# A change to a kernel

A Trainium2 kernel in raw Bass. Each change is traced through the code before it is run; then its result is given, and at the end why.

## The inputs

From the reference program:

~~~python
kernel_name = 'mk_seq_postln_d2_jaxref_r8_7d7fcf'
~~~

The reference program's inputs, by name, type and shape:

~~~text
L0_attn_x: float32 [8, 256, 128]
L0_attn_Wq: float32 [128, 128]
L0_attn_bq: float32 [128]
L0_attn_Wk: float32 [128, 128]
L0_attn_bk: float32 [128]
L0_attn_Wv: float32 [128, 128]
L0_attn_bv: float32 [128]
L0_attn_Wo: float32 [128, 128]
L0_attn_bo: float32 [128]
L0_ffn_Ws: float32 [128, 8]
L0_ffn_bs: float32 [8]
L0_ffn_W1: float32 [8, 128, 512]
L0_ffn_b1: float32 [8, 512]
L0_ffn_W2: float32 [8, 512, 128]
L0_ffn_b2: float32 [8, 128]
L1_attn_Wq: float32 [128, 128]
L1_attn_bq: float32 [128]
L1_attn_Wl: float32 [128, 32]
L1_attn_bl: float32 [32]
L1_attn_Wk: float32 [32, 128]
L1_attn_bk: float32 [128]
L1_attn_Wv: float32 [32, 128]
L1_attn_bv: float32 [128]
L1_attn_Wo: float32 [128, 128]
L1_attn_bo: float32 [128]
L1_ffn_keys: float32 [16, 128]
L1_ffn_w1: float32 [16, 512, 128]
L1_ffn_b1: float32 [16, 512]
L1_ffn_w2: float32 [16, 128, 512]
L1_ffn_b2: float32 [16, 128]
L1_ffn_rw: float32 [16, 128]
L1_ffn_rb: float32 [16]
~~~

## The kernel

This version passes the check below. Parts that the changes do not touch are left out, as marked.

~~~python
from contextlib import ExitStack
import numpy as np
import concourse.bass as bass
from concourse import mybir
F32 = mybir.dt.float32
F16 = mybir.dt.float16
BF16 = mybir.dt.bfloat16
I32 = mybir.dt.int32
ALU = mybir.AluOpType
ACT = mybir.ActivationFunctionType
AX = mybir.AxisListType
P = 128
TOK = 2048
NT = TOK // P
L = 256
NB = TOK // L
H = 16
HD = 8
HP = 32
NJ = H // 4
NROW = 3 * HD
MUNIT = 64.0
SCALE = float(np.float32(1.0) / np.sqrt(np.float32(HD)))
EPS = 1e-5
E0, E1 = 8, 16
F = 512
NF = F // P
CAP = TOK // E0
TOPK = 4
LAT = 32
CH = 512
NCH = TOK // CH
NBITS = 30
def soft_units(u):
    return {2: [0], 3: [1], 4: [2], 5: [3], 6: [4], 7: [5, 6], 8: [7], 9: [8], 10: [9], 11: [10, 11],
            12: [12], 13: [13], 14: [14], 15: [15]}.get(u, [])
def program(nc, d):
    ctx = ExitStack()
    with ctx:
        def sb(name, shape, dt=F32):
            return ctx.enter_context(nc.sbuf_tensor(name, shape, dt))
        def sem(name):
            return ctx.enter_context(nc.semaphore(name))
# ... lines 44 to 46 left out
        ones_b = sb("ones_b", [P, P], BF16)
        ones = sb("ones", [P, P])
# ... lines 49 to 51 left out
        wqkv0 = sb("wqkv0", [P, 3 * P])
        braw = sb("braw", [3, 4 * P])
        bsplit = sb("bsplit", [3, 4 * P], BF16)
# ... lines 55 to 58 left out
        XB = sb("XB", [P, NT, P])
        wq1 = sb("wq1", [P, P])
        wl1 = sb("wl1", [P, LAT])
        bl1 = sb("bl1", [LAT, 1])
        wkv1 = sb("wkv1", [LAT + 1, 2 * P])
# ... lines 64 to 73 left out
        X = sb("X", [P, NT, P])
        XT = sb("XT", [P, TOK])
        Y = sb("Y", [P, NT, P])
# ... lines 77 to 80 left out
        xr = sb("xr", [P, 2, L])
        latT = sb("latT", [LAT + 1, L])
        qk = sb("qk", [P, 2, 2 * P])
        vraw = sb("vraw", [P, 2, P])
        rt1 = sb("rt1", [P, 2, 2 * P])
        rt2 = sb("rt2", [P, 2, 2 * P])
        aug = [sb(f"aug{i}", [P, 2, 2 * H, HP], F16) for i in range(2)]
        vaug = [sb(f"vaug{i}", [P, 2, H, HP]) for i in range(2)]
        QT = [sb(f"QT{i}", [P, NJ, L], F16) for i in range(2)]
        KC = sb("KC", [P, NJ, L], F16)
        KB = [sb(f"KB{i}", [P, NJ, 4, L], F16) for i in range(2)]
        QT2 = sb("QT2", [P, NJ, L], F16)
        mx = sb("mx", [P, 2, H])
        mneg = sb("mneg", [P, 2, H])
        prob = sb("prob", [P, 8, 2, L])
        OT = sb("OT", [P, 2, 2, L])
# ... lines 97 to 122 left out
        bank = [ctx.enter_context(nc.psum_tensor(f"bank{i}", [P, 512], F32)) for i in range(8)]
        half = [b[:, :].bitcast(F16) for b in bank]
        S1B, STB, OTB, M5, M6, M7 = (0, 1), (2, 3), 4, 5, 6, 7
# ... lines 126 to 129 left out
        xr_ready = [sem("xr_ready0"), sem("xr_ready1")]
        lat_done = sem("lat_done")
        lat_ready = sem("lat_ready")
        proj_done = sem("proj_done")
        qkv_ready = sem("qkv_ready")
        rope_step = sem("rope_step")
        split_step = sem("split_step")
        aug_ready = sem("aug_ready")
        vaug_ready = sem("vaug_ready")
        tq_done = sem("tq_done")
        tq_ready = sem("tq_ready")
        tk_done = sem("tk_done")
        tk_ready = sem("tk_ready")
        kb_ready = sem("kb_ready")
        bias_step = sem("bias_step")
        xb_ready = sem("xb_ready")
        s1_done = sem("s1_done")
# ... lines 147 to 149 left out
        tq2_done = sem("tq2_done")
        tq2_ready = sem("tq2_ready")
        st_done = sem("st_done")
# ... lines 153 to 157 left out
        on_ready = sem("on_ready")
# ... lines 159 to 161 left out
        y_ready = sem("y_ready")
# ... lines 163 to 192 left out
        N_CONST, N_WEIGHT = 6, 17
# ... lines 194 to 219 left out
            def batch_in(lay, b, slot):
                g = b + NB * lay
                if not (isinstance(b, int) and g < 2):
                    sp.wait_ge(proj_done, 2 * (g - 1))
                sp.dma_start(xr[:, slot, :], XT[:, bass.ds(b * L, L)]).then_inc(xr_ready[slot], 16)
            def batches_in(lay):
                batch_in(lay, 0, 0)
                batch_in(lay, 1, 1)
                with sp.Fori(1, NB // 2) as bh:
                    batch_in(lay, 2 * bh, 0)
                    batch_in(lay, 2 * bh + 1, 1)
# ... lines 231 to 251 left out
        def _(pool):
# ... lines 253 to 263 left out
            def build_aug(lay, b, par):
                g = b + NB * lay
                first = isinstance(b, int) and g < 2
                pool.wait_ge(qkv_ready, 2 * g + 2)
                src = qk
                v4 = lambda t: t[:, :, :].rearrange("p t (h x) -> p t h x", x=HD)
                if lay == 0:
                    n = 2 * P // HD
                    cos = ropec[:, :, :].unsqueeze(2).to_broadcast([P, 2, n, HD])
                    sin = ropes[:, :, :].unsqueeze(2).to_broadcast([P, 2, n, HD])
                    hh = HD // 2
                    for t in range(2):
                        nc.gpsimd.tensor_tensor(v4(rt1)[:, t], v4(qk)[:, t], cos[:, t], ALU.mult).then_inc(rope_step, 1)
                        nc.gpsimd.tensor_tensor(v4(rt2)[:, t, :, 0:hh], v4(qk)[:, t, :, hh:HD], sin[:, t, :, 0:hh],
                                                ALU.mult).then_inc(rope_step, 1)
                        nc.gpsimd.tensor_tensor(v4(rt2)[:, t, :, hh:HD], v4(qk)[:, t, :, 0:hh], sin[:, t, :, hh:HD],
                                                ALU.mult).then_inc(rope_step, 1)
                    pool.wait_ge(rope_step, 7 * g + 6)
                    nc.gpsimd.tensor_tensor(rt1[:, :, :], rt1[:, :, :], rt2[:, :, :], ALU.add).then_inc(rope_step, 1)
                    pool.wait_ge(rope_step, 7 * g + 7)
                    src = rt1
                if not first:
                    pool.wait_ge(tq2_done, g - 1)
                A = aug[par]
                s4 = v4(src)
                one = ones[:, 0:HD].unsqueeze(1).unsqueeze(1).to_broadcast([P, H, 2, HD])
                for t in range(2):
                    qin = s4[:, t, 0:H, :].unsqueeze(2).to_broadcast([P, H, 2, HD])
                    kin = s4[:, t, H:2 * H, :].unsqueeze(2).to_broadcast([P, H, 2, HD])
                    qout = A[:, t, 0:H, 0:2 * HD].rearrange("p h (r x) -> p h r x", x=HD)
                    kout = A[:, t, H:2 * H, 0:4 * HD].rearrange("p h (r y) -> p h r y", r=2)[:, :, :, 0:HD]
                    nc.gpsimd.tensor_tensor(qout, qin, one, ALU.mult).then_inc(split_step, 1)
                    nc.gpsimd.tensor_tensor(kout, kin, one, ALU.mult).then_inc(split_step, 1)
                nc.gpsimd.memset(A[:, :, 0:H, NROW:NROW + 2], 0.0)
                pool.wait_ge(split_step, 4 * g + 4)
                for t in range(2):
                    nc.gpsimd.tensor_tensor(A[:, t, 0:H, 2 * HD:3 * HD], s4[:, t, 0:H, :], A[:, t, 0:H, 0:HD],
                                            ALU.subtract)
                    last = nc.gpsimd.tensor_tensor(A[:, t, H:2 * H, HD:2 * HD], s4[:, t, H:2 * H, :],
                                                   A[:, t, H:2 * H, 0:HD], ALU.subtract)
                last.then_inc(aug_ready, 1)
            def spread_keys(lay, b, par, pair):
                g = b + NB * lay
                pool.wait_ge(tk_ready, 2 * g + pair + 1)
                if not (isinstance(b, int) and g < 2):
                    pool.wait_ge(st_done, 16 * (g - 2) + 8 * pair + 8)
                js = slice(2 * pair, 2 * pair + 2)
                one = ones[0:HP, 0:1].unsqueeze(1).to_broadcast([HP, 2, L])
                nc.gpsimd.tensor_tensor(KB[par][0:HP, js, 0, :], KC[0:HP, js, :], one, ALU.mult)
                for q in range(1, 4):
                    rows = slice(HP * q, HP * q + HP)
                    src = KC[rows, js, :].bitcast(I32)
                    last = nc.gpsimd.tensor_copy(KB[par][rows, js, q, :].bitcast(I32), src)
                last.then_inc(kb_ready, 1)
                pool.wait_ge(kb_ready, 2 * g + pair + 1)
            def build_vaug(lay, b, par):
                g = b + NB * lay
                if not (isinstance(b, int) and g < 2):
                    pool.wait_ge(av_done, 4 * (g - 1))
                v = vraw[:, :, :].rearrange("p t (h x) -> p t h x", x=HD)
                one = ones[:, 0:HD].unsqueeze(1).unsqueeze(1).to_broadcast([P, 2, H, HD])
                nc.gpsimd.tensor_tensor(vaug[par][:, :, :, 0:HD], v, one, ALU.mult).then_inc(vaug_ready, 1)
            def pool_iteration(lay, i, par):
                nxt = 1 - par
                build_aug(lay, i + 1, nxt)
                spread_keys(lay, i + 1, nxt, 0)
                spread_keys(lay, i + 1, nxt, 1)
                build_vaug(lay, i + 1, nxt)
            pool.wait_ge(consts_in, 16 * N_CONST)
            pool.wait_ge(x_in, 32)
            pool.wait_ge(weights_in, 16 * N_WEIGHT)
            for lay in range(2):
                if lay == 1:
                    pool.wait_ge(xn_ready, 2 * NT)
                nc.gpsimd.tensor_tensor(XB[:, :, :], X[:, :, :], bo[lay][:, :].unsqueeze(1).to_broadcast([P, NT, P]),
                                        ALU.add).then_inc(xb_ready, 1)
                build_aug(lay, 0, 0)
                spread_keys(lay, 0, 0, 0)
                spread_keys(lay, 0, 0, 1)
                build_vaug(lay, 0, 0)
                pool_iteration(lay, 0, 0)
                pool_iteration(lay, 1, 1)
# ... lines 346 to 349 left out
                pool_iteration(lay, NB - 2, 0)
            pool.wait_ge(xn_ready, 3 * NT)
            nc.gpsimd.tensor_tensor(xsq[:, :, :], X[:, :, :], X[:, :, :], ALU.mult).then_inc(xsq_ready, 1)
        @block.tensor
        def _(pe):
            def s1(lay, i, par, u):
                g = i + NB * lay
                qt, j, qp = u // 8, (u % 8) // 2, u % 2
                if u == 0:
                    pe.wait_ge(tq_ready, g + 1)
                if u in (0, 4):
                    pe.wait_ge(kb_ready, 2 * g + u // 4 + 1)
                if not (isinstance(i, int) and g == 0 and u < 2):
                    pe.wait_ge(s1_used, 16 * g + u - 1)
                nc.tensor.matmul(bank[S1B[u % 2]][:, :], QT[par][:, j, P * qt:P * qt + P],
                                 KB[par][:, j, 2 * qp:2 * qp + 2, :], start=True, stop=True).then_inc(s1_done, 1)
            def st(lay, b, par, v):
                g = b + NB * lay
                j, q = v // 4, v % 4
                if v == 0:
                    pe.wait_ge(tq2_ready, g + 1)
                if not (isinstance(b, int) and g == 0 and v < 2):
                    pe.wait_ge(exp_done, 16 * g + v - 1)
                for kt in range(2):
                    last = nc.tensor.matmul(bank[STB[v % 2]][:, L * kt:L * kt + L],
                                            KB[par][:, j, q, P * kt:P * kt + P], QT2[:, j, :],
                                            start=True, stop=True)
                last.then_inc(st_done, 1)
            def av(lay, b, par, j):
                g = b + NB * lay
                if j == 0:
                    pe.wait_ge(vaug_ready, g + 1)
                if j == 0 and not (isinstance(b, int) and g == 0):
                    pe.wait_ge(ot_ready, 2 * g)
                if j == 2:
                    pe.wait_ge(ot_ready, 2 * g + 1)
                pe.wait_ge(exp_done, 16 * g + 4 * j + 4)
                for kt in range(2):
                    for q in range(4):
                        last = nc.tensor.matmul(bank[OTB][HP * q:HP * q + HP, L * (j % 2):L * (j % 2) + L],
                                                vaug[par][:, kt, 4 * j + q, :], prob[:, (4 * j + q) % 8, kt, :],
                                                start=(kt == 0), stop=(kt == 1))
                last.then_inc(av_done, 1)
            def bt(lay, b, pair):
                g = b + NB * lay
                pe.wait_ge(ot_ready, 2 * g + pair + 1)
                for t in range(2):
                    for jj in range(2):
                        at = P * (2 * t + jj)
                        last = nc.tensor.transpose(bank[M7][:, at:at + P], OT[:, pair, jj, P * t:P * t + P], ident[:, :])
                last.then_inc(bt_done, 1)
            def pe_iteration(lay, i, par, mx_on, soft_on, front_on, tail_on):
                g = i + NB * lay
                nxt = 1 - par
                for u in range(16):
                    if mx_on:
                        s1(lay, i, par, u)
                    if u == 0 and tail_on:
                        pe.wait_ge(on_ready, 2 * (g - 2) + 1)
                        bt(lay, i - 2, 1)
                    if u == 1 and soft_on:
                        pe.wait_ge(m_ready, g)
                        if tail_on:
                            pe.wait_ge(on_ready, 2 * (g - 2) + 2)
                        elif lay == 1:
                            pe.wait_ge(y_ready, NB)
                        for j in range(NJ):
                            for t in range(2):
                                last = nc.tensor.transpose(half[M7][:, L * j + P * t:L * j + P * t + P],
                                                           aug[nxt][:, t, 4 * j:4 * j + 4, :], ident_h[:, :])
                        last.then_inc(tq2_done, 1)
                    if soft_on:
                        for v in soft_units(u):
                            st(lay, i - 1, nxt, v)
                    if u == 0 and front_on:
                        front_latent(lay, i + 1, nxt)
                    if u == 2 and front_on:
                        front_proj(lay, i + 1, nxt)
                    if u == 5 and tail_on:
                        pe.wait_ge(tq2_ready, g) if soft_on else None
                        pe.wait_ge(on_ready, 2 * (g - 2) + 2)
                        for t in range(2):
                            last = nc.tensor.transpose(bank[M7][:, P * t:P * t + P], on[:, t, :, :], ident[:, :])
                        last.then_inc(ox_done, 1)
                    if u == 8 and tail_on:
                        pe.wait_ge(ox_ready, g - 1)
                        for t in range(2):
                            last = nc.tensor.matmul(bank[M7][:, P * t:P * t + P], oxT[:, P * t:P * t + P], wo[lay][:, :],
                                                    start=True, stop=True)
                        last.then_inc(pj_done, 1)
                    if u == 8 and soft_on:
                        av(lay, i - 1, nxt, 0)
                    if u == 11 and soft_on:
                        av(lay, i - 1, nxt, 1)
                    if u == 13 and front_on:
                        front_transposes(lay, i + 1, nxt)
                    if u == 14 and soft_on:
                        if tail_on:
                            pe.wait_ge(y_ready, g - 1)
                        else:
                            pe.wait_ge(tq2_ready, g)
                        bt(lay, i - 1, 0)
                    if u == 15 and soft_on:
                        av(lay, i - 1, nxt, 2)
                if soft_on:
                    av(lay, i - 1, nxt, 3)
            def front_latent(lay, b, par):
                g = b + NB * lay
                pe.wait_ge(xr_ready[par], 8 * (g - par) + 16)
                if not (isinstance(b, int) and g == 0):
                    pe.wait_ge(tq_ready, g)
                    pe.wait_ge(tk_ready, 2 * g)
                if lay == 1:
                    nc.tensor.matmul(bank[M5][0:LAT, 0:L], wl1[:, :], xr[:, par, :], start=True,
                                     stop=True).then_inc(lat_done, 1)
            def front_proj(lay, b, par):
                if lay == 1:
                    pe.wait_ge(lat_ready, b + 1)
                for t in range(2):
                    tok = xr[:, par, P * t:P * t + P]
                    if lay == 0:
                        nc.tensor.matmul(bank[M5 + t][:, 0:3 * P], tok, wqkv0[:, :], start=True, stop=False)
                        last = nc.tensor.matmul(bank[M5 + t][:, 0:3 * P], ones_b[0:3, :], bsplit[:, 0:3 * P],
                                                start=False, stop=True)
                    else:
                        nc.tensor.matmul(bank[M5 + t][:, 0:P], tok, wq1[:, :], start=True, stop=False)
                        nc.tensor.matmul(bank[M5 + t][:, 0:P], ones_b[0:3, :], bsplit[:, 3 * P:4 * P], start=False,
                                         stop=True)
                        last = nc.tensor.matmul(bank[M5 + t][:, P:3 * P], latT[:, P * t:P * t + P], wkv1[:, :],
                                                start=True, stop=True)
                    last.then_inc(proj_done, 1)
            def front_transposes(lay, b, par):
                g = b + NB * lay
                pe.wait_ge(aug_ready, g + 1)
                for half_at, base, done in ((M5, 0, tq_done), (M6, H, tk_done)):
                    for j in range(NJ):
                        for t in range(2):
                            last = nc.tensor.transpose(half[half_at][:, L * j + P * t:L * j + P * t + P],
                                                       aug[par][:, t, base + 4 * j:base + 4 * j + 4, :], ident_h[:, :])
                    last.then_inc(done, 1)
            def turn(n):
                for c in range(4):
                    pe.wait_ge(xn_ready, NT * n + 4 * c + 4)
                    for t in range(4):
                        last = nc.tensor.transpose(bank[c][:, P * t:P * t + P], X[:, 4 * c + t, :], ident[:, :])
                    last.then_inc(xt_done, 1)
# ... lines 496 to 518 left out
            def hidden(slot, c, k, base):
                for f in range(NF):
                    if base is not None:
                        pe.wait_ge(gelu_done, base + f)
                    nc.tensor.matmul(bank[f][:, :], w1[:, slot, P * f:P * f + P], XT[:, CH * c:CH * c + CH],
                                     start=True, stop=True).then_inc(h_done, 1)
# ... lines 525 to 558 left out
            for lay in range(2):
                if lay == 1:
                    pe.wait_ge(xt_ready, 8)
                front_latent(lay, 0, 0)
                front_proj(lay, 0, 0)
                front_transposes(lay, 0, 0)
                pe_iteration(lay, 0, 0, True, False, True, False)
                pe_iteration(lay, 1, 1, True, True, True, False)
# ... lines 567 to 595 left out
        def _(act):
            def act_iteration(lay, i, par, mx_on, soft_on, front_on, tail_on):
                g = i + NB * lay
                nxt = 1 - par
                for u in range(16):
                    if soft_on:
                        for v in soft_units(u):
                            gb = g - 1
                            act.wait_ge(st_done, 16 * gb + v + 1)
                            if v % 4 == 0 and not (isinstance(i, int) and gb == 0 and v < 8):
                                act.wait_ge(av_done, 4 * gb + v // 4 - 1)
                            nc.scalar.activation(prob[:, v % 8, :, :], bank[STB[v % 2]][:, :], ACT.Exp,
                                                 scale=SCALE).then_inc(exp_done, 1)
                    if u == 0 and front_on:
                        lat_evac(lay, i + 1)
                    if u == 2 and front_on:
                        front_evac(lay, i + 1)
                    if u == 6 and tail_on:
                        act.wait_ge(ox_done, g - 1)
                        nc.scalar.copy(oxT[:, :], bank[M7][:, 0:L]).then_inc(ox_ready, 1)
                    if u == 12 and soft_on:
                        ot_evac(lay, i - 1, 0)
                if front_on:
                    keys_evac(lay, i + 1)
                if soft_on:
                    ot_evac(lay, i - 1, 1)
            def ot_evac(lay, b, pair):
                g = b + NB * lay
                act.wait_ge(av_done, 4 * g + 2 * pair + 2)
                if not (isinstance(b, int) and g == 0):
                    act.wait_ge(bt_done, 2 * g + pair - 1)
                nc.scalar.copy(OT[:, pair, :, :], bank[OTB][:, :]).then_inc(ot_ready, 1)
            def lat_evac(lay, b):
                if lay == 1:
                    act.wait_ge(lat_done, b + 1)
                    nc.scalar.activation(latT[0:LAT, :], bank[M5][0:LAT, 0:L], ACT.Identity,
                                         bias=bl1[:, 0:1]).then_inc(lat_ready, 1)
            def keys_evac(lay, b):
                g = b + NB * lay
                act.wait_ge(tk_done, g + 1)
                if not (isinstance(b, int) and g == 0):
                    act.wait_ge(kb_ready, 2 * g)
                for pair in range(2):
                    nc.scalar.copy(KC[:, 2 * pair:2 * pair + 2, :],
                                   half[M6][:, 2 * L * pair:2 * L * pair + 2 * L]).then_inc(tk_ready, 1)
            def front_evac(lay, b):
                g = b + NB * lay
                if not (isinstance(b, int) and g == 0):
                    act.wait_ge(aug_ready, g)
                    act.wait_ge(vaug_ready, g)
                for t in range(2):
                    act.wait_ge(proj_done, 2 * g + t + 1)
                    nc.scalar.copy(qk[:, t, :], bank[M5 + t][:, 0:2 * P])
                    nc.scalar.copy(vraw[:, t, :], bank[M5 + t][:, 2 * P:3 * P]).then_inc(qkv_ready, 1)
            def std(n):
                act.wait_ge(var_ready, n + 1)
                nc.scalar.activation(rstd[:, :], mv[:, :, 1], ACT.Sqrt).then_inc(std_ready, 1)
            def turn_evac(n):
                for c in range(0, 4, 2):
                    act.wait_ge(xt_done, 4 * n + c + 1)
                    nc.scalar.copy(XT[:, CH * c:CH * c + CH], bank[c][:, :]).then_inc(xt_ready, 1)
            def gates_evac(lay, E):
                for c in range(4):
                    act.wait_ge(gt_done, 4 * lay + c + 1)
                    nc.scalar.copy(gateT[0:E, CH * c:CH * c + CH], bank[c][0:E, :]).then_inc(gt_ready, 1)
            def gelus(lay, E, func):
                base = CHL0 * lay
                def chunk(e, k):
                    kd = base + e * NCH + k
                    if not (isinstance(e, int) and kd < 2):
                        act.wait_ge(eo_done, kd - 1)
                    for f in range(NF):
                        act.wait_ge(h_done, NF * kd + f + 1)
                        nc.scalar.activation(hid[:, k % 2, f, :], bank[f][:, :], func,
                                             bias=b1[:, k // NCH, f:f + 1]).then_inc(gelu_done, 1)
                for k in range(2 * NCH):
                    chunk(0, k)
                with act.Fori(1, E // 2) as eh:
                    e = 2 * eh
                    for k in range(2 * NCH):
                        chunk(e, k)
            act.wait_ge(weights_in, 16 * N_WEIGHT)
            act.wait_ge(zeroed, 2)
            for lay in range(2):
                lat_evac(lay, 0)
                front_evac(lay, 0)
                keys_evac(lay, 0)
                act_iteration(lay, 0, 0, True, False, True, False)
                act_iteration(lay, 1, 1, True, True, True, False)
                with act.Fori(1, NB // 2 - 1) as ih:
# ... lines 686 to 695 left out
                E = (E0, E1)[lay]
# ... lines 697 to 703 left out
        def _(dve):
            steps = [0]
            def step(ins):
                steps[0] += 1
                ins.then_inc(rstep, 1)
                dve.wait_ge(rstep, steps[0])
            def dve_iteration(lay, i, par, mx_on, soft_on, front_on, tail_on):
                g = i + NB * lay
                nxt = 1 - par
                for u in range(16):
                    if mx_on:
                        qt, h = u // 8, 2 * (u % 8)
                        dve.wait_ge(s1_done, 16 * g + u + 1)
                        m_at = mx[:, qt, h:h + 2]
                        nc.vector.tensor_reduce(m_at, bank[S1B[u % 2]][:, :].rearrange("p (j k) -> p j k", j=2), AX.X,
                                                ALU.max).then_inc(s1_used, 1)
                    if u == 1 and tail_on:
                        norm(lay, i - 2, 1)
                    if u == 2 and soft_on:
                        dve.wait_ge(tq2_done, g)
                        if not (isinstance(i, int) and g == 1):
                            dve.wait_ge(st_done, 16 * (g - 1))
                        nc.vector.tensor_copy(QT2[:, :, :], half[M7]).then_inc(tq2_ready, 1)
                    if u == 9 and tail_on:
                        dve.wait_ge(pj_done, g - 1)
                        at = bass.ds(2 * (i - 2), 2)
                        nc.vector.tensor_tensor(Y[:, at, :], bank[M7][:, 0:2 * P].rearrange("p (t c) -> p t c", t=2),
                                                XB[:, at, :], ALU.add).then_inc(y_ready, 1)
                    if u == 14 and front_on:
                        q_evac(lay, i + 1, nxt)
                    if u == 15 and soft_on:
                        norm(lay, i - 1, 0)
                if mx_on:
                    dve.wait_ge(s1_used, 16 * g + 16)
                    nc.vector.tensor_scalar(mneg[:, :, :], mx[:, :, :], -1.0 / MUNIT, None, ALU.mult).then_inc(m_step, 1)
                    dve.wait_ge(m_step, 2 * g + 1)
                    nc.vector.tensor_copy(aug[par][:, :, 0:H, NROW], mneg[:, :, :]).then_inc(m_step, 1)
                    dve.wait_ge(m_step, 2 * g + 2)
                    nc.vector.tensor_tensor(aug[par][:, :, 0:H, NROW + 1], mneg[:, :, :], aug[par][:, :, 0:H, NROW],
                                            ALU.subtract).then_inc(m_ready, 1)
            def q_evac(lay, b, par):
                g = b + NB * lay
                dve.wait_ge(tq_done, g + 1)
                if not (isinstance(b, int) and g < 2):
                    dve.wait_ge(s1_done, 16 * (g - 1))
                nc.vector.tensor_copy(QT[par][:, :, :], half[M5]).then_inc(tq_ready, 1)
            def norm(lay, b, pair):
                g = b + NB * lay
                dve.wait_ge(bt_done, 2 * g + pair + 1)
                o = bank[M7][:, :].rearrange("p (h x) -> p h x", x=HP)
                nc.vector.reciprocal(rden[:, pair, :], o[:, :, HD]).then_inc(rden_ready, 1)
                dve.wait_ge(rden_ready, 2 * g + pair + 1)
                if not (isinstance(b, int) and g == 0):
                    dve.wait_ge(ox_done, g)
                for t in range(2):
                    last = nc.vector.tensor_tensor(on[:, t, 8 * pair:8 * pair + 8, :], o[:, 8 * t:8 * t + 8, 0:HD],
                                                   rden[:, pair, 8 * t:8 * t + 8].unsqueeze(2).to_broadcast([P, 8, HD]),
                                                   ALU.mult)
                last.then_inc(on_ready, 1)
# ... lines 763 to 779 left out
            def turn_evac(n):
                for c in range(1, 4, 2):
                    dve.wait_ge(xt_done, 4 * n + c + 1)
                    nc.vector.tensor_copy(XT[:, CH * c:CH * c + CH], bank[c][:, :]).then_inc(xt_ready, 1)
            def bc(ap, E):
                return ap.unsqueeze(2).to_broadcast([P, NT, E])
            def select_first_layer():
                E = E0
# ... lines 788 to 840 left out
            def select_second_layer():
                E = E1
# ... lines 843 to 900 left out
            def bias_next(ins, n):
                ins.then_inc(bias_step, 1)
                dve.wait_ge(bias_step, n)
# ... lines 904 to 911 left out
                                                         in1=brest[:, :], op0=ALU.mult, op1=ALU.add), 5 + r)
            for lay in range(2):
                q_evac(lay, 0, 0)
                dve.wait_ge(xb_ready, lay + 1)
                dve_iteration(lay, 0, 0, True, False, True, False)
                dve_iteration(lay, 1, 1, True, True, True, False)
                with dve.Fori(1, NB // 2 - 1) as ih:
# ... lines 919 to 924 left out
                dve_iteration(lay, NB + 1, 1, False, False, False, True)
                dve.wait_ge(y_ready, NB * (lay + 1))
                layernorm(2 * lay, Y)
                turn_evac(2 * lay)
# ... lines 929 to 938 left out
def shape_constants():
# ... lines 940 to 942 left out
    lay = lambda a: np.ascontiguousarray(a.reshape(2, P, HD).transpose(1, 0, 2))
    bit = (1 << np.arange(NBITS - 1, -1, -1)).astype(np.int32)
    return {
# ... lines 946 to 948 left out
        "c_bits": np.tile(np.repeat(bit, E0)[None, :], (P, 1)),
# ... lines 950 to 952 left out
def kernel(**inputs):
# ... lines 954 to 984 left out
    for name, v in arrays.items():
        d[name] = nc.dram_tensor("in_" + name, v.shape, mybir.dt.from_np(v.dtype), kind="ExternalInput").ap()
    d["out"] = nc.dram_tensor("out", (TOK, P), F32, kind="ExternalOutput").ap()
# ... lines 988 to 991 left out
~~~

## The check

Each version is built for the chip and then run in the instruction-level simulator with its race detector on. The run must end, and the outputs must be finite and agree with the reference within bounds. A version can fail by a data race, a semaphore race, a deadlock, NaN or inf, wrong values, a read of memory that it has not written, or a refusal by the build. The simulator fills memory that was never written with NaN and refuses most reads of bytes that still belong to an earlier tile.

## Change 1, to the kernel above

~~~diff
--- before.py
+++ after.py
@@ -81,13 +81,12 @@
         xr = sb("xr", [P, 2, L])
         latT = sb("latT", [LAT + 1, L])
         qk = sb("qk", [P, 2, 2 * P])
-        vraw = sb("vraw", [P, 2, P])
+        vraw = [sb(f"vraw{i}", [P, 2, P]) for i in range(2)]
         rt1 = sb("rt1", [P, 2, 2 * P])
         rt2 = sb("rt2", [P, 2, 2 * P])
         aug = [sb(f"aug{i}", [P, 2, 2 * H, HP], F16) for i in range(2)]
         vaug = [sb(f"vaug{i}", [P, 2, H, HP]) for i in range(2)]
         QT = [sb(f"QT{i}", [P, NJ, L], F16) for i in range(2)]
-        KC = sb("KC", [P, NJ, L], F16)
         KB = [sb(f"KB{i}", [P, NJ, 4, L], F16) for i in range(2)]
         QT2 = sb("QT2", [P, NJ, L], F16)
         mx = sb("mx", [P, 2, H])
@@ -139,8 +138,8 @@
         tq_done = sem("tq_done")
         tq_ready = sem("tq_ready")
         tk_done = sem("tk_done")
-        tk_ready = sem("tk_ready")
-        kb_ready = sem("kb_ready")
+        kb_act = sem("kb_act")
+        kb_dve = sem("kb_dve")
         bias_step = sem("bias_step")
         xb_ready = sem("xb_ready")
         s1_done = sem("s1_done")
@@ -283,7 +282,7 @@
                     pool.wait_ge(rope_step, 7 * g + 7)
                     src = rt1
                 if not first:
-                    pool.wait_ge(tq2_done, g - 1)
+                    pool.wait_ge(tq2_done, 2 * (g - 1))
                 A = aug[par]
                 s4 = v4(src)
                 one = ones[:, 0:HD].unsqueeze(1).unsqueeze(1).to_broadcast([P, H, 2, HD])
@@ -292,8 +291,11 @@
                     kin = s4[:, t, H:2 * H, :].unsqueeze(2).to_broadcast([P, H, 2, HD])
                     qout = A[:, t, 0:H, 0:2 * HD].rearrange("p h (r x) -> p h r x", x=HD)
                     kout = A[:, t, H:2 * H, 0:4 * HD].rearrange("p h (r y) -> p h r y", r=2)[:, :, :, 0:HD]
-                    nc.gpsimd.tensor_tensor(qout, qin, one, ALU.mult).then_inc(split_step, 1)
-                    nc.gpsimd.tensor_tensor(kout, kin, one, ALU.mult).then_inc(split_step, 1)
+                    if t == 0:
+                        nc.gpsimd.tensor_tensor(qout, qin, one, ALU.mult).then_inc(split_step, 1)
+                    else:
+                        nc.gpsimd.tensor_scalar(qout, qin, 1.0, None, ALU.mult).then_inc(split_step, 1)
+                    nc.gpsimd.tensor_scalar(kout, kin, 1.0, None, ALU.mult).then_inc(split_step, 1)
                 nc.gpsimd.memset(A[:, :, 0:H, NROW:NROW + 2], 0.0)
                 pool.wait_ge(split_step, 4 * g + 4)
                 for t in range(2):
@@ -302,32 +304,16 @@
                     last = nc.gpsimd.tensor_tensor(A[:, t, H:2 * H, HD:2 * HD], s4[:, t, H:2 * H, :],
                                                    A[:, t, H:2 * H, 0:HD], ALU.subtract)
                 last.then_inc(aug_ready, 1)
-            def spread_keys(lay, b, par, pair):
-                g = b + NB * lay
-                pool.wait_ge(tk_ready, 2 * g + pair + 1)
-                if not (isinstance(b, int) and g < 2):
-                    pool.wait_ge(st_done, 16 * (g - 2) + 8 * pair + 8)
-                js = slice(2 * pair, 2 * pair + 2)
-                one = ones[0:HP, 0:1].unsqueeze(1).to_broadcast([HP, 2, L])
-                nc.gpsimd.tensor_tensor(KB[par][0:HP, js, 0, :], KC[0:HP, js, :], one, ALU.mult)
-                for q in range(1, 4):
-                    rows = slice(HP * q, HP * q + HP)
-                    src = KC[rows, js, :].bitcast(I32)
-                    last = nc.gpsimd.tensor_copy(KB[par][rows, js, q, :].bitcast(I32), src)
-                last.then_inc(kb_ready, 1)
-                pool.wait_ge(kb_ready, 2 * g + pair + 1)
             def build_vaug(lay, b, par):
                 g = b + NB * lay
                 if not (isinstance(b, int) and g < 2):
                     pool.wait_ge(av_done, 4 * (g - 1))
-                v = vraw[:, :, :].rearrange("p t (h x) -> p t h x", x=HD)
+                v = vraw[par][:, :, :].rearrange("p t (h x) -> p t h x", x=HD)
                 one = ones[:, 0:HD].unsqueeze(1).unsqueeze(1).to_broadcast([P, 2, H, HD])
                 nc.gpsimd.tensor_tensor(vaug[par][:, :, :, 0:HD], v, one, ALU.mult).then_inc(vaug_ready, 1)
             def pool_iteration(lay, i, par):
                 nxt = 1 - par
                 build_aug(lay, i + 1, nxt)
-                spread_keys(lay, i + 1, nxt, 0)
-                spread_keys(lay, i + 1, nxt, 1)
                 build_vaug(lay, i + 1, nxt)
             pool.wait_ge(consts_in, 16 * N_CONST)
             pool.wait_ge(x_in, 32)
@@ -338,8 +324,6 @@
                 nc.gpsimd.tensor_tensor(XB[:, :, :], X[:, :, :], bo[lay][:, :].unsqueeze(1).to_broadcast([P, NT, P]),
                                         ALU.add).then_inc(xb_ready, 1)
                 build_aug(lay, 0, 0)
-                spread_keys(lay, 0, 0, 0)
-                spread_keys(lay, 0, 0, 1)
                 build_vaug(lay, 0, 0)
                 pool_iteration(lay, 0, 0)
                 pool_iteration(lay, 1, 1)
@@ -358,7 +342,8 @@
                 if u == 0:
                     pe.wait_ge(tq_ready, g + 1)
                 if u in (0, 4):
-                    pe.wait_ge(kb_ready, 2 * g + u // 4 + 1)
+                    pe.wait_ge(kb_act, 2 * g + u // 4 + 1)
+                    pe.wait_ge(kb_dve, 2 * g + u // 4 + 1)
                 if not (isinstance(i, int) and g == 0 and u < 2):
                     pe.wait_ge(s1_used, 16 * g + u - 1)
                 nc.tensor.matmul(bank[S1B[u % 2]][:, :], QT[par][:, j, P * qt:P * qt + P],
@@ -366,8 +351,8 @@
             def st(lay, b, par, v):
                 g = b + NB * lay
                 j, q = v // 4, v % 4
-                if v == 0:
-                    pe.wait_ge(tq2_ready, g + 1)
+                if v in (0, 8):
+                    pe.wait_ge(tq2_ready, 2 * g + v // 8 + 1)
                 if not (isinstance(b, int) and g == 0 and v < 2):
                     pe.wait_ge(exp_done, 16 * g + v - 1)
                 for kt in range(2):
@@ -405,33 +390,37 @@
                     if mx_on:
                         s1(lay, i, par, u)
                     if u == 0 and tail_on:
-                        pe.wait_ge(on_ready, 2 * (g - 2) + 1)
-                        bt(lay, i - 2, 1)
+                        av(lay, i - 2, par, 3)
                     if u == 1 and soft_on:
                         pe.wait_ge(m_ready, g)
-                        if tail_on:
-                            pe.wait_ge(on_ready, 2 * (g - 2) + 2)
-                        elif lay == 1:
-                            pe.wait_ge(y_ready, NB)
+                        if mx_on:
+                            pe.wait_ge(kb_act, 2 * g + 2)
+                            pe.wait_ge(kb_dve, 2 * g + 2)
                         for j in range(NJ):
                             for t in range(2):
-                                last = nc.tensor.transpose(half[M7][:, L * j + P * t:L * j + P * t + P],
+                                last = nc.tensor.transpose(half[M6][:, L * j + P * t:L * j + P * t + P],
                                                            aug[nxt][:, t, 4 * j:4 * j + 4, :], ident_h[:, :])
-                        last.then_inc(tq2_done, 1)
+                            if j % 2:
+                                last.then_inc(tq2_done, 1)
                     if soft_on:
                         for v in soft_units(u):
                             st(lay, i - 1, nxt, v)
-                    if u == 0 and front_on:
-                        front_latent(lay, i + 1, nxt)
-                    if u == 2 and front_on:
-                        front_proj(lay, i + 1, nxt)
-                    if u == 5 and tail_on:
-                        pe.wait_ge(tq2_ready, g) if soft_on else None
+                    if front_on:
+                        if u == 1 and lay == 1:
+                            front_latent(lay, i + 1, nxt)
+                        if u == 1 + lay:
+                            front_proj(lay, i + 1, nxt, 0)
+                        if u == 2 + lay:
+                            front_proj(lay, i + 1, nxt, 1)
+                    if u == 3 and tail_on:
+                        pe.wait_ge(on_ready, 2 * (g - 2) + 1)
+                        bt(lay, i - 2, 1)
+                    if u == 6 and tail_on:
                         pe.wait_ge(on_ready, 2 * (g - 2) + 2)
                         for t in range(2):
                             last = nc.tensor.transpose(bank[M7][:, P * t:P * t + P], on[:, t, :, :], ident[:, :])
                         last.then_inc(ox_done, 1)
-                    if u == 8 and tail_on:
+                    if u == 9 and tail_on:
                         pe.wait_ge(ox_ready, g - 1)
                         for t in range(2):
                             last = nc.tensor.matmul(bank[M7][:, P * t:P * t + P], oxT[:, P * t:P * t + P], wo[lay][:, :],
@@ -446,41 +435,45 @@
                     if u == 14 and soft_on:
                         if tail_on:
                             pe.wait_ge(y_ready, g - 1)
-                        else:
-                            pe.wait_ge(tq2_ready, g)
                         bt(lay, i - 1, 0)
                     if u == 15 and soft_on:
                         av(lay, i - 1, nxt, 2)
-                if soft_on:
-                    av(lay, i - 1, nxt, 3)
             def front_latent(lay, b, par):
                 g = b + NB * lay
                 pe.wait_ge(xr_ready[par], 8 * (g - par) + 16)
                 if not (isinstance(b, int) and g == 0):
                     pe.wait_ge(tq_ready, g)
-                    pe.wait_ge(tk_ready, 2 * g)
-                if lay == 1:
-                    nc.tensor.matmul(bank[M5][0:LAT, 0:L], wl1[:, :], xr[:, par, :], start=True,
-                                     stop=True).then_inc(lat_done, 1)
-            def front_proj(lay, b, par):
-                if lay == 1:
+                nc.tensor.matmul(bank[M5][0:LAT, 0:L], wl1[:, :], xr[:, par, :], start=True,
+                                 stop=True).then_inc(lat_done, 1)
+            def front_proj(lay, b, par, t):
+                g = b + NB * lay
+                if lay == 1 and t == 0:
                     pe.wait_ge(lat_ready, b + 1)
-                for t in range(2):
-                    tok = xr[:, par, P * t:P * t + P]
-                    if lay == 0:
-                        nc.tensor.matmul(bank[M5 + t][:, 0:3 * P], tok, wqkv0[:, :], start=True, stop=False)
-                        last = nc.tensor.matmul(bank[M5 + t][:, 0:3 * P], ones_b[0:3, :], bsplit[:, 0:3 * P],
-                                                start=False, stop=True)
-                    else:
-                        nc.tensor.matmul(bank[M5 + t][:, 0:P], tok, wq1[:, :], start=True, stop=False)
-                        nc.tensor.matmul(bank[M5 + t][:, 0:P], ones_b[0:3, :], bsplit[:, 3 * P:4 * P], start=False,
-                                         stop=True)
-                        last = nc.tensor.matmul(bank[M5 + t][:, P:3 * P], latT[:, P * t:P * t + P], wkv1[:, :],
-                                                start=True, stop=True)
-                    last.then_inc(proj_done, 1)
+                if lay == 0 and t == 0:
+                    pe.wait_ge(xr_ready[par], 8 * (g - par) + 16)
+                    if not (isinstance(b, int) and g == 0):
+                        pe.wait_ge(tq_ready, g)
+                if t == 1:
+                    pe.wait_ge(qkv_ready, 2 * g + 1)
+                tok = xr[:, par, P * t:P * t + P]
+                if lay == 0:
+                    nc.tensor.matmul(bank[M5][:, 0:3 * P], tok, wqkv0[:, :], start=True, stop=False)
+                    last = nc.tensor.matmul(bank[M5][:, 0:3 * P], ones_b[0:3, :], bsplit[:, 0:3 * P],
+                                            start=False, stop=True)
+                else:
+                    nc.tensor.matmul(bank[M5][:, 0:P], tok, wq1[:, :], start=True, stop=False)
+                    nc.tensor.matmul(bank[M5][:, 0:P], ones_b[0:3, :], bsplit[:, 3 * P:4 * P], start=False, stop=True)
+                    last = nc.tensor.matmul(bank[M5][:, P:3 * P], latT[:, P * t:P * t + P], wkv1[:, :],
+                                            start=True, stop=True)
+                last.then_inc(proj_done, 1)
             def front_transposes(lay, b, par):
                 g = b + NB * lay
                 pe.wait_ge(aug_ready, g + 1)
+                if isinstance(b, int) and b == 1:
+                    pe.wait_ge(kb_act, 2 * g)
+                    pe.wait_ge(kb_dve, 2 * g)
+                elif not (isinstance(b, int) and b == 0):
+                    pe.wait_ge(tq2_ready, 2 * (g - 1))
                 for half_at, base, done in ((M5, 0, tq_done), (M6, H, tk_done)):
                     for j in range(NJ):
                         for t in range(2):
@@ -559,8 +552,10 @@
             for lay in range(2):
                 if lay == 1:
                     pe.wait_ge(xt_ready, 8)
-                front_latent(lay, 0, 0)
-                front_proj(lay, 0, 0)
+                if lay == 1:
+                    front_latent(lay, 0, 0)
+                front_proj(lay, 0, 0, 0)
+                front_proj(lay, 0, 0, 1)
                 front_transposes(lay, 0, 0)
                 pe_iteration(lay, 0, 0, True, False, True, False)
                 pe_iteration(lay, 1, 1, True, True, True, False)
@@ -598,6 +593,14 @@
                 g = i + NB * lay
                 nxt = 1 - par
                 for u in range(16):
+                    if u == 1 and soft_on:
+                        for part in range(2):
+                            act.wait_ge(tq2_done, 2 * g)
+                            if part == 0 and not (isinstance(i, int) and g == 1):
+                                act.wait_ge(st_done, 16 * (g - 1))
+                            at = slice(2 * part, 2 * part + 2)
+                            nc.scalar.copy(QT2[:, at, :], half[M6][:, 2 * L * part:2 * L * part + 2 * L])\
+                                .then_inc(tq2_ready, 1)
                     if soft_on:
                         for v in soft_units(u):
                             gb = g - 1
@@ -606,47 +609,55 @@
                                 act.wait_ge(av_done, 4 * gb + v // 4 - 1)
                             nc.scalar.activation(prob[:, v % 8, :, :], bank[STB[v % 2]][:, :], ACT.Exp,
                                                  scale=SCALE).then_inc(exp_done, 1)
-                    if u == 0 and front_on:
-                        lat_evac(lay, i + 1)
-                    if u == 2 and front_on:
-                        front_evac(lay, i + 1)
-                    if u == 6 and tail_on:
+                    if u == 1 and tail_on:
+                        ot_evac(lay, i - 2, 1)
+                    if u == 1 and front_on and lay == 1:
+                        lat_evac(i + 1)
+                    if front_on and u == 1 + lay:
+                        front_evac(lay, i + 1, nxt, 0)
+                    if front_on and u == 2 + lay:
+                        front_evac(lay, i + 1, nxt, 1)
+                    if u == 7 and tail_on:
                         act.wait_ge(ox_done, g - 1)
                         nc.scalar.copy(oxT[:, :], bank[M7][:, 0:L]).then_inc(ox_ready, 1)
                     if u == 12 and soft_on:
                         ot_evac(lay, i - 1, 0)
+                    if u == 14 and front_on:
+                        keys_evac(lay, i + 1, nxt, 0)
                 if front_on:
-                    keys_evac(lay, i + 1)
-                if soft_on:
-                    ot_evac(lay, i - 1, 1)
+                    keys_evac(lay, i + 1, nxt, 1)
             def ot_evac(lay, b, pair):
                 g = b + NB * lay
                 act.wait_ge(av_done, 4 * g + 2 * pair + 2)
                 if not (isinstance(b, int) and g == 0):
                     act.wait_ge(bt_done, 2 * g + pair - 1)
                 nc.scalar.copy(OT[:, pair, :, :], bank[OTB][:, :]).then_inc(ot_ready, 1)
-            def lat_evac(lay, b):
-                if lay == 1:
-                    act.wait_ge(lat_done, b + 1)
-                    nc.scalar.activation(latT[0:LAT, :], bank[M5][0:LAT, 0:L], ACT.Identity,
-                                         bias=bl1[:, 0:1]).then_inc(lat_ready, 1)
-            def keys_evac(lay, b):
+            def lat_evac(b):
+                act.wait_ge(lat_done, b + 1)
+                if not isinstance(b, int) or b > 0:
+                    act.wait_ge(proj_done, 2 * (b + NB))
+                nc.scalar.activation(latT[0:LAT, :], bank[M5][0:LAT, 0:L], ACT.Identity,
+                                     bias=bl1[:, 0:1]).then_inc(lat_ready, 1)
+            def keys_evac(lay, b, par, pair):
                 g = b + NB * lay
                 act.wait_ge(tk_done, g + 1)
-                if not (isinstance(b, int) and g == 0):
-                    act.wait_ge(kb_ready, 2 * g)
-                for pair in range(2):
-                    nc.scalar.copy(KC[:, 2 * pair:2 * pair + 2, :],
-                                   half[M6][:, 2 * L * pair:2 * L * pair + 2 * L]).then_inc(tk_ready, 1)
-            def front_evac(lay, b):
-                g = b + NB * lay
-                if not (isinstance(b, int) and g == 0):
+                if not (isinstance(b, int) and g < 2):
+                    act.wait_ge(st_done, 16 * (g - 2) + 8 * pair + 8)
+                for q in range(2):
+                    rows, js = slice(HP * q, HP * q + HP), slice(2 * pair, 2 * pair + 2)
+                    last = nc.scalar.copy(KB[par][rows, js, q, :],
+                                          half[M6][rows, 2 * L * pair:2 * L * pair + 2 * L].rearrange(
+                                              "p (j k) -> p j k", j=2))
+                last.then_inc(kb_act, 1)
+            def front_evac(lay, b, par, t):
+                g = b + NB * lay
+                if t == 0 and not (isinstance(b, int) and g == 0):
                     act.wait_ge(aug_ready, g)
-                    act.wait_ge(vaug_ready, g)
-                for t in range(2):
-                    act.wait_ge(proj_done, 2 * g + t + 1)
-                    nc.scalar.copy(qk[:, t, :], bank[M5 + t][:, 0:2 * P])
-                    nc.scalar.copy(vraw[:, t, :], bank[M5 + t][:, 2 * P:3 * P]).then_inc(qkv_ready, 1)
+                if t == 0 and not (isinstance(b, int) and g < 2):
+                    act.wait_ge(vaug_ready, g - 1)
+                act.wait_ge(proj_done, 2 * g + t + 1)
+                nc.scalar.copy(qk[:, t, :], bank[M5][:, 0:2 * P])
+                nc.scalar.copy(vraw[par][:, t, :], bank[M5][:, 2 * P:3 * P]).then_inc(qkv_ready, 1)
             def std(n):
                 act.wait_ge(var_ready, n + 1)
                 nc.scalar.activation(rstd[:, :], mv[:, :, 1], ACT.Sqrt).then_inc(std_ready, 1)
@@ -677,9 +688,12 @@
             act.wait_ge(weights_in, 16 * N_WEIGHT)
             act.wait_ge(zeroed, 2)
             for lay in range(2):
-                lat_evac(lay, 0)
-                front_evac(lay, 0)
-                keys_evac(lay, 0)
+                if lay == 1:
+                    lat_evac(0)
+                front_evac(lay, 0, 0, 0)
+                front_evac(lay, 0, 0, 1)
+                keys_evac(lay, 0, 0, 0)
+                keys_evac(lay, 0, 0, 1)
                 act_iteration(lay, 0, 0, True, False, True, False)
                 act_iteration(lay, 1, 1, True, True, True, False)
                 with act.Fori(1, NB // 2 - 1) as ih:
@@ -717,20 +731,16 @@
                         m_at = mx[:, qt, h:h + 2]
                         nc.vector.tensor_reduce(m_at, bank[S1B[u % 2]][:, :].rearrange("p (j k) -> p j k", j=2), AX.X,
                                                 ALU.max).then_inc(s1_used, 1)
-                    if u == 1 and tail_on:
+                    if u == 4 and tail_on:
                         norm(lay, i - 2, 1)
-                    if u == 2 and soft_on:
-                        dve.wait_ge(tq2_done, g)
-                        if not (isinstance(i, int) and g == 1):
-                            dve.wait_ge(st_done, 16 * (g - 1))
-                        nc.vector.tensor_copy(QT2[:, :, :], half[M7]).then_inc(tq2_ready, 1)
-                    if u == 9 and tail_on:
+                    if u == 10 and tail_on:
                         dve.wait_ge(pj_done, g - 1)
                         at = bass.ds(2 * (i - 2), 2)
                         nc.vector.tensor_tensor(Y[:, at, :], bank[M7][:, 0:2 * P].rearrange("p (t c) -> p t c", t=2),
                                                 XB[:, at, :], ALU.add).then_inc(y_ready, 1)
                     if u == 14 and front_on:
                         q_evac(lay, i + 1, nxt)
+                        keys_evac(lay, i + 1, nxt, 0)
                     if u == 15 and soft_on:
                         norm(lay, i - 1, 0)
                 if mx_on:
@@ -741,6 +751,19 @@
                     dve.wait_ge(m_step, 2 * g + 2)
                     nc.vector.tensor_tensor(aug[par][:, :, 0:H, NROW + 1], mneg[:, :, :], aug[par][:, :, 0:H, NROW],
                                             ALU.subtract).then_inc(m_ready, 1)
+                if front_on:
+                    keys_evac(lay, i + 1, nxt, 1)
+            def keys_evac(lay, b, par, pair):
+                g = b + NB * lay
+                dve.wait_ge(tk_done, g + 1)
+                if not (isinstance(b, int) and g < 2):
+                    dve.wait_ge(st_done, 16 * (g - 2) + 8 * pair + 8)
+                for q in range(2, 4):
+                    rows, js = slice(HP * q, HP * q + HP), slice(2 * pair, 2 * pair + 2)
+                    last = nc.vector.tensor_copy(KB[par][rows, js, q, :],
+                                                 half[M6][rows, 2 * L * pair:2 * L * pair + 2 * L].rearrange(
+                                                     "p (j k) -> p j k", j=2))
+                last.then_inc(kb_dve, 1)
             def q_evac(lay, b, par):
                 g = b + NB * lay
                 dve.wait_ge(tq_done, g + 1)
@@ -912,6 +935,8 @@
                                                          in1=brest[:, :], op0=ALU.mult, op1=ALU.add), 5 + r)
             for lay in range(2):
                 q_evac(lay, 0, 0)
+                keys_evac(lay, 0, 0, 0)
+                keys_evac(lay, 0, 0, 1)
                 dve.wait_ge(xb_ready, lay + 1)
                 dve_iteration(lay, 0, 0, True, False, True, False)
                 dve_iteration(lay, 1, 1, True, True, True, False)
~~~

### Trace

1. Hunks, in order.
- `vraw` becomes two buffers and `KC` goes.
- `tk_ready`/`kb_ready` become `kb_act`/`kb_dve`.
- `build_aug` waits `tq2_done` at `2 * (g - 1)`, and three of its four casts per batch become `tensor_scalar`.
- `spread_keys` goes, and `build_vaug` reads `vraw[par]`.
- `s1` waits both kb semaphores; `st` waits `tq2_ready` at v 0 and 8.
- In `pe_iteration`, `av(…,3)` moves to the next iteration's u=0, the second q transposes move from M7 to M6, the projection is split over u, and `bt(i-2,1)`, ox and pj move to u=3, 6, 9.
- `front_proj` uses M5 for both t; `front_transposes` gets new M6 waits.
- ACT takes the QT2 copy, the later `ot_evac(…,1)`, split front evacuations, and keys for rows 0–63.
- DVE takes keys for rows 64–127 and moves norm and Y to u=4 and u=10.

2. Space and operands. `KC` frees 4·256·2 = 2048 bytes per partition and `vraw` adds 1024, so SBUF shrinks. The semaphore count is unchanged. Key copies read f16 from PSUM into f16 SBUF on ACT and DVE; the Trainium skill's PSUM page allows any-dtype reads there. Both sides have shape [32, 2, 256], starting at partitions 0, 32, 64, 96. GpSimd `tensor_scalar` touches only SBUF, with the same 4-D views as the former multiply by ones. Closed.

3. Do all KB bytes get written? Slot q is written on rows `HP*q` to `HP*q+31`, the same blocks `spread_keys` wrote; the off-diagonal rows rest on initial zeroing in lines left out. DVE is a new writer there. Its `tk_done` wait follows PE's `aug_ready` wait, hence Pool's earlier work; ACT waits `zeroed` 2. The source `half[M6][rows, 512*pair…]` holds j = 2·pair and 2·pair+1, matching `js`. Closed.

4. Do ACT and DVE collide in M6 during `keys_evac`? ACT covers quadrants 0 and 1, DVE quadrants 2 and 3. The PSUM page reports that different quadrants of one bank run clean at the same time. No overlap.

5. M6 reuse. First trips, layer 0: batch 0 keys go to M6 and both engines reach kb 2. In iteration 0, `front_transposes(b=1)` waits `kb_act` and `kb_dve` at 2. In iteration 1 (g=1), u=1 waits both at 4, which is batch 1's second pair, then writes tq2. `front_transposes(b=2)` waits `tq2_ready` 2·(2-1)=2, which is batch 0's two copies. Middle, g=5: kb ≥ 12 covers batches 0–5; the front of batch 6 waits `tq2_ready` 10, batches 0–4. Last, i=8: `mx_on` is false and there is no kb wait, but iteration 7 fronts nothing, and its `st` at v=8 already waited `tq2_ready` 14, batch 6's copies. Layer 1, b=0 has no M6 wait, but PE's own `st` waited `tq2_ready` 16 for batch 7. M6 is ordered throughout, apart from expert phases partly left out.

6. QT2. ACT waits `tq2_done, 2 * g` before either part, so even the first half is read only after all eight transposes; PE and ACT do not meet in M6. Overwriting QT2 needs `st_done, 16 * (g - 1)`, all of batch g-2. At i=1 of layer 1, g=9: 18 and 128, both right. `st` v=0 needs 2g+1 (j 0,1) and v=8 needs 2g+2 (j 2,3). Pool's 2(g-1) covers batch g-2's reads of `aug[par]`.

7. M5 shared by both projections. t=0 waits `tq_ready, g`, the q evacuation of batch g-1. t=1 waits `qkv_ready, 2 * g + 1`, incremented by the `vraw` copy, which follows the `qk` copy on ACT's strict FIFO. Does the transposing phase overwrite t=1 unread? `aug_ready, g + 1` follows Pool's `qkv_ready, 2 * g + 2`. In layer 1 the latent also lands in M5; `lat_ready` precedes t=0. `latT` is rewritten only after `proj_done` 2(b+8), all of batch g-1. Ordered.

8. `qk` and `vraw`. `front_evac` t=0 waits `aug_ready, g`, so batch g-1 has consumed `qk`. `vraw[par]` was last read for batch g-2; `vaug_ready, g - 1` covers it. For g=0 and 1 the two buffers are fresh. Layer 1 b=0 waits 7, which covers batch 6. Correct.

9. Late `av(…,3)`. At iteration i it uses `vaug[par]` of batch i-2, same parity, and prob slots 4–7. Exp v=4 of batch i-1 waits `av_done` 4gb, which includes it; v=0 waits 4gb-1 and touches only slots 0–3. `ot_evac(i-2,1)` at u=1 waits 4(g-2)+4, and `av(i-1,0)` waits `ot_ready` 2(g-1), so OTB is evacuated first. `OT[:,1]` waits `bt_done` 2g', the preceding batch's `bt(…,1)`. With dynamic batch 0 that value is zero and passes.

10. Does the delay deadlock Pool? `build_vaug(i+1)` waits `av_done` 4i, met at iteration i+1, u=0. That needs only `s1` u=0, fed by `build_aug(i+1)`, which Pool issues earlier. The next front projection is at u=1 or 2, and its ACT wait is for vaug of batch i-1, already built. No cycle.

11. M7 sequence: `bt(i-2,0)` at u=14, norm at u=15, `bt(i-2,1)` at u=3 behind `on_ready` 2(g-2)+1, norm at u=4, ox at u=6 behind `on_ready` 2(g-2)+2, oxT at u=7, pj at u=9 behind `ox_ready`, Y at u=10, and the next `bt` behind `y_ready, g - 1`. For i=1 there is no M7 wait: layer 0 has no prior use, and in layer 1, as to layer 0's attention use of M7, DVE waited `y_ready` 8 before its layernorm, which precedes PE's `xn_ready` and `xt_ready` waits. The removed `y_ready, NB` wait is replaced by that chain.

12. KB and loop progress. Rewriting KB pair p waits `st_done` 16(g-2)+8p+8, after PE's older `s1` reads. At iteration i, ACT's u=14 copies need transposes from PE u=13, and pair 1 follows exp 15. DVE's pair 1 follows its reductions. PE's u=1 waits for both then close. ACT u=2 (layer 0) needs `st` v=0 then projection t=1, which PE issues in that order; layer 1 shifts the projection by one. Tail: iteration 9 runs `av(7,3)` with par 1, the parity of batch 7, then `ot_evac`, `bt` and norm. No engine waits backwards.

13. Weighing: the riskiest access is the M6 sharing between keys and second q transposes; `pe.wait_ge(kb_act, 2 * g + 2)` with its DVE twin, and `pe.wait_ge(tq2_ready, 2 * (g - 1))`, close it. No fault was found; the residual risk lies in omitted zeroing and expert lines. The forecast is a pass.

Verdict before the run: it passes the check (chance of passing: 86 in 100).

### Result

The version passed the check.

## Why change 1 passed

A near version failed with a data race:

~~~text
PsumBankConflict: PSUM bank conflict (core 0): Activation READ(bank6) and the earlier PE WRITE(bank6) both use PSUM bank 6, partitions 0-31, and nothing orders them: the earlier instruction is PE instruction #66 and engine Activation is only synchronized with PE instructions through #62.
Prior Instruction I-686 :  PE Matmult out=[dt.float16@bank6_set+896:[[1024, 128], [1, 128]]] in=[dt.float16@ident_h_set:[[128, 128], [1, 128]], dt.float16@aug0_set+1408:[[2048, 128], [1, 128]]] start_tensor_calc=True stop_tensor_calc=True is_transpose=True tile_size=(128, 128) tile_position=(0, 0)  update:S[tq2_done]++1
[cut]
~~~

From that version to this one:

~~~diff
--- before.py
+++ after.py
@@ -596,5 +596,5 @@
                     if u == 1 and soft_on:
                         for part in range(2):
-                            act.wait_ge(tq2_done, 2 * g - 1 + part)
+                            act.wait_ge(tq2_done, 2 * g)
                             if part == 0 and not (isinstance(i, int) and g == 1):
                                 act.wait_ge(st_done, 16 * (g - 1))
~~~

The easiest place to break is the new QT2 evacuation. PE writes eight transposes into `half[M6]` and raises `tq2_done` after j=1 and after j=3 (`if j % 2:`), so a half-count invites an early first copy. All eight land in one PSUM bank, so column halves are no protection.

In the near version ACT's part 0 waited `2 * g - 1 + part`, which is 2g−1, met after j=1. Its read could then overlap the j=2 and j=3 transposes. The message shows this: ACT is synchronized through PE #62 and the conflicting write is #66, four transposes later. That write is at bank6 +896 = 256·3 + 128, so j=3, t=1, and it carries `update:S[tq2_done]++1`. The reader is likely the part 0 copy; its instruction is not printed.

The passing line `act.wait_ge(tq2_done, 2 * g)` holds both parts until the eighth transpose. The rule is in the message ("both use PSUM bank 6, partitions 0-31, and nothing orders them") and on the Trainium skill's PSUM page: two engines must be kept apart per bank and 32-partition quadrant, whatever the columns.

The other M6 hand-offs between attention batches hold by PE's `kb_act`/`kb_dve` waits at 2g+2 before the second transposes, and in `front_transposes` by `tq2_ready`, or for b = 1 by the kb waits at 2g; at i=8 and at layer 1's b=0, which have neither wait, PE's own `st` has already waited `tq2_ready`.

On a chip. No chip run of this version is shown, and a pass in the simulator leaves that open.

The trace in hindsight. The forecast was right. Step 6 decided it: it saw that `tq2_done, 2 * g` precedes even the first half's read, the exact line the near version lacked; step 5 closed the rest of M6.

Step 10 is false in two places. "its ACT wait is for vaug of batch i-1": the front in iteration i+1 is batch i+2, so `vaug_ready, g - 1` asks for i+1 increments, through batch i. "That needs only `s1` u=0": `av` itself also waits `exp_done, 16 * g + 4 * j + 4`. Neither makes a cycle.

Step 3 rested on left-out zeroing; step 11 on left-out `layernorm` and expert lines. The pass settles, for the simulator, the doubts about those lines, the M6 quadrant split and progress.

To carry over. When a PSUM evacuation is split into column parts and moved to another engine, check that every part waits for the last PE write to that bank, or that PE holds its later writes there until the part is read, because the hazard is per bank and quadrant, not per column.
